# A change to a kernel

A Trainium2 kernel in raw Bass. Each change is traced through the code before it is run; then its result is given, and at the end why.

## The inputs

From the reference program:

~~~python
kernel_name = 'mk_metaformer_d2_conv_nhwc128_r4_13f1d5'
~~~

The reference program's inputs, by name, type and shape:

~~~text
x: float32 [1, 128, 128, 32]
L0_conv_mask: float32 [1, 128, 128]
L0_conv_ln1_w: float32 [32]
L0_conv_ln1_b: float32 [32]
L0_conv_pi_w: float32 [32, 32]
L0_conv_pi_b: float32 [32]
L0_conv_gi_w: float32 [32, 32]
L0_conv_gi_b: float32 [32]
L0_conv_ln2_w: float32 [16]
L0_conv_ln2_b: float32 [16]
L0_conv_po_w: float32 [16, 32]
L0_conv_po_b: float32 [32]
L0_conv_go_w: float32 [16, 32]
L0_conv_go_b: float32 [32]
L0_ffn_W: float32 [32, 32]
L0_ffn_V: float32 [32, 32]
L0_ffn_gamma: float32 [32]
L0_ffn_beta: float32 [32]
L1_conv_mask: float32 [1, 128, 128]
L1_conv_ln_in_w: float32 [32]
L1_conv_ln_in_b: float32 [32]
L1_conv_w_ap: float32 [32, 32]
L1_conv_b_ap: float32 [32]
L1_conv_w_ag: float32 [32, 32]
L1_conv_b_ag: float32 [32]
L1_conv_w_bp: float32 [32, 32]
L1_conv_b_bp: float32 [32]
L1_conv_w_bg: float32 [32, 32]
L1_conv_b_bg: float32 [32]
L1_conv_ln_out_w: float32 [32]
L1_conv_ln_out_b: float32 [32]
L1_conv_w_z: float32 [32, 32]
L1_conv_b_z: float32 [32]
L1_conv_w_g: float32 [32, 32]
L1_conv_b_g: float32 [32]
L1_ffn_router_w: float32 [32, 8]
L1_ffn_router_b: float32 [8]
L1_ffn_expert_w: float32 [8, 32, 32]
L1_ffn_expert_b: float32 [8, 32]
~~~

## The kernel

This version passes the check below. Parts that the changes do not touch are left out, as marked.

~~~python
from contextlib import ExitStack
import concourse.bass as bass
from concourse import mybir
ALU = mybir.AluOpType
ACT = mybir.ActivationFunctionType
AX = mybir.AxisListType
F32 = mybir.dt.float32
BF16 = mybir.dt.bfloat16
I32 = mybir.dt.int32
P = 128
C = 32
D2 = C // 2
S = P // C
TILES = P // S
GROUP = 4
GROUPS = TILES // GROUP
BANK = 512
EXPERTS = 8
CHUNK = 16
NCHUNKS = P * P // CHUNK
EPS_LN = 1e-5
# ... lines 22 to 31 left out
def build(nc, a, out):
    ctx = ExitStack()
    with ctx:
        def sb(name, shape, dt=F32):
            return ctx.enter_context(nc.sbuf_tensor(name, shape, dt))
        def sem(name):
            return ctx.enter_context(nc.semaphore(name))
        x = sb("x", [P, P, C])
        centred = sb("centred", [P, P * C])
# ... lines 41 to 51 left out
        mean = sb("mean", [P, P])
        var = sb("var", [P, P])
        sd = sb("sd", [P, P])
        rstd = sb("rstd", [P, P])
# ... lines 56 to 58 left out
        y_cm = gated_t[:, 0:C, :]
        ends = sb("ends", [P, 2 * P + 1])
        xd = gated[:, 0:C, :]
        ident = sb("ident", [P, P])
# ... lines 63 to 96 left out
        bst = sb("bst", [P, GROUPS, 6])
# ... lines 98 to 104 left out
        E8 = EXPERTS
# ... lines 106 to 111 left out
        ps = ctx.enter_context(nc.psum_tensor("ps", [P, 8 * BANK], F32))
        def bank(b, n=1):
            return ps[:, b * BANK:(b + n) * BANK]
# ... lines 115 to 117 left out
        ld_a = sem("ld_a")
# ... lines 119 to 148 left out
        s_step = [sem(f"s_step{st}") for st in range(2)]
        s_state = [sem(f"s_state{st}") for st in range(2)]
        r_step = [sem(f"r_step{st}") for st in range(2)]
        r_state = [sem(f"r_state{st}") for st in range(2)]
        ends_kept = sem("ends_kept")
        ends_again = sem("ends_again")
        flag_turned = sem("flag_turned")
        flag_set = sem("flag_set")
        y_turn = sem("y_turn")
        y_added = sem("y_added")
# ... lines 159 to 165 stand in the diff
        bn_act = sem("bn_act")
        bn_done = sem("bn_done")
        bn_var = sem("bn_var")
        block = ctx.enter_context(nc.Block())
        steps = [0]
        def chain(eng, ins):
            steps[0] += 1
            ins.then_inc(dve_step, 1)
            eng.wait_ge(dve_step, steps[0])
        class Norm:
            def __init__(self, name, chans, scale, eps):
                self.chans, self.scale, self.eps = chans, scale, eps
                self.meaned = sem(name + "_meaned")
                self.centred = sem(name + "_centred")
# ... lines 180 to 182 left out
                self.done = sem(name + "_done")
        QUARTERS = 4
        QT = P // QUARTERS
        def tok(t, q, chans):
            v = t.rearrange("p (j c) -> p j c", c=chans)
            return v[:, q * QT:(q + 1) * QT, :]
        def bcast(v, n):
            return v.unsqueeze(2).to_broadcast([P, v.shape[1], n])
        def norm_dve(dve, nm, src, ready, centre=False, meanwhile=None):
            cbuf = centred[:, 0:P * nm.chans]
            sbuf = squares[:, 0:P * nm.chans]
            def second(q):
                dve.wait_ge(nm.squared, q + 1)
                dve.tensor_reduce(var[:, q * QT:(q + 1) * QT], tok(sbuf, q, nm.chans), AX.X,
                                  ALU.add).then_inc(nm.varied, 1)
            for q in range(QUARTERS):
                ready(q)
                cols = slice(q * QT, (q + 1) * QT)
                chain(dve, dve.tensor_reduce(sums[:, cols], src(q), AX.X, ALU.add))
                ins = dve.tensor_scalar(mean[:, cols], sums[:, cols], 1.0 / nm.chans, None, ALU.mult)
                ins.then_inc(nm.meaned, 1)
                if centre:
                    dve.wait_ge(nm.meaned, q + 1)
                    dve.tensor_tensor(tok(cbuf, q, nm.chans), src(q), bcast(mean[:, cols], nm.chans),
                                      ALU.subtract).then_inc(nm.centred, 1)
                if q:
                    second(q - 1)
            second(QUARTERS - 1)
            dve.wait_ge(nm.varied, QUARTERS)
            dve.tensor_scalar(sd[:, :], var[:, :], nm.scale / nm.chans, nm.eps, ALU.mult,
                              ALU.add).then_inc(nm.varied, 1)
            if meanwhile:
                meanwhile()
            dve.wait_ge(nm.rooted, 1)
            chain(dve, dve.reciprocal(rstd2[:, :], var[:, :]))
            chain(dve, dve.tensor_tensor(newton[:, :], rstd2[:, :], rstd2[:, :], ALU.mult))
            chain(dve, dve.scalar_tensor_tensor(newton[:, :], newton[:, :], -0.5, sd[:, :], ALU.mult, ALU.mult))
            dve.scalar_tensor_tensor(rstd[:, :], newton[:, :], 1.5, rstd2[:, :], ALU.add,
                                     ALU.mult).then_inc(nm.done, 1)
            dve.wait_ge(nm.done, 1)
        def norm_pool(pool, nm, src):
            cbuf = centred[:, 0:P * nm.chans]
            for q in range(QUARTERS):
                pool.wait_ge(nm.meaned, q + 1)
                pool.tensor_tensor(tok(cbuf, q, nm.chans), src(q),
                                   bcast(mean[:, q * QT:(q + 1) * QT], nm.chans),
                                   ALU.subtract).then_inc(nm.centred, 1)
        def norm_act(act, nm, meanwhile=None):
            n = QT * nm.chans
            for q in range(QUARTERS):
                act.wait_ge(nm.centred, q + 1)
                act.activation(squares[:, q * n:(q + 1) * n], centred[:, q * n:(q + 1) * n],
                               ACT.Square).then_inc(nm.squared, 1)
            if meanwhile:
                meanwhile()
            act.wait_ge(nm.varied, QUARTERS + 1)
            act.activation(var[:, :], sd[:, :], ACT.Sqrt).then_inc(nm.rooted, 1)
        def quarter(t, q):
            return t[:, q * QT:(q + 1) * QT]
        def take_mean(dve, nm, src, q, ready, centre=False):
            ready(q)
            chain(dve, dve.tensor_reduce(quarter(sums, q), src(q), AX.X, ALU.add))
            dve.tensor_scalar(quarter(mean, q), quarter(sums, q), 1.0 / nm.chans, None,
                              ALU.mult).then_inc(nm.meaned, 1)
            if centre:
                dve.wait_ge(nm.meaned, q + 1)
                dve.tensor_tensor(tok(centred[:, 0:P * nm.chans], q, nm.chans), src(q),
                                  bcast(quarter(mean, q), nm.chans), ALU.subtract).then_inc(nm.centred, 1)
        def take_var(dve, nm, q):
            dve.wait_ge(nm.squared, q + 1)
            chain(dve, dve.tensor_reduce(quarter(var, q), tok(squares[:, 0:P * nm.chans], q, nm.chans), AX.X,
                                         ALU.add))
            dve.tensor_scalar(quarter(sd, q), quarter(var, q), nm.scale / nm.chans, nm.eps, ALU.mult,
                              ALU.add).then_inc(nm.varied, 1)
        def take_rstd(dve, nm, q):
            dve.wait_ge(nm.rooted, q + 1)
            r2, nw = quarter(rstd2, q), quarter(newton, q)
# ... lines 260 to 266 stand in the diff
                    take_mean(dve, nm, src, q, ready)
            if centre:
                for q in range(QUARTERS):
                    take_mean(dve, nm, src, q, ready, True)
            m(0)
            m(1)
# ... lines 273 to 284 stand in the diff
            gate(0, 0, True)
# ... lines 286 to 293 stand in the diff
                    gate(2 * it + b - 2, b, False)
            gate(GROUPS - 2, 0, False)
            gate(GROUPS - 1, 1, False)
        def fused_pool(pool, nm, src, work, centre=False):
            def sub(q):
                if not centre and q < QUARTERS:
                    pool.wait_ge(nm.meaned, q + 1)
                    pool.tensor_tensor(tok(centred[:, 0:P * nm.chans], q, nm.chans), src(q),
                                       bcast(quarter(mean, q), nm.chans), ALU.subtract).then_inc(nm.centred, 1)
            for q in range(QUARTERS):
                sub(q)
            with pool.Fori(0, GROUPS // 2) as it:
                work(2 * it, 0, False)
                work(2 * it + 1, 1, False)
        def fused_act(act, nm, copy, gate, meanwhile=None):
            n = QT * nm.chans
            def square(q):
                if q < QUARTERS:
                    act.wait_ge(nm.centred, q + 1)
                    act.activation(squares[:, q * n:(q + 1) * n], centred[:, q * n:(q + 1) * n],
                                   ACT.Square).then_inc(nm.squared, 1)
            def root(q):
                if q < QUARTERS:
                    act.wait_ge(nm.varied, q + 1)
                    act.activation(quarter(var, q), quarter(sd, q), ACT.Sqrt).then_inc(nm.rooted, 1)
            square(0)
            if meanwhile:
                meanwhile()
# ... lines 322 to 335 left out
            for g in range(4, GROUPS):
                copy(g, g % 2, False)
                gate(g - 1, (g - 1) % 2, False)
            gate(GROUPS - 1, 1, False)
        both = dict(scale=1.0 + EPS_LN, eps=EPS_LN * EPS_C)
# ... lines 341 to 343 left out
        n_c = Norm("nc", C, **both)
        n_z = Norm("nz", C, 1.0, EPS_LN)
        n_d = Norm("nd", C, 1.0, EPS_LN)
        def x_q(q):
            return x[:, q * QT:(q + 1) * QT, :]
        def prod_q(q):
            return prod[:, :].rearrange("p (c j) -> p j c", j=P)[:, q * QT:(q + 1) * QT, :]
# ... lines 351 to 360 left out
        p_a, p_o, p_b, p_c, p_z, p_d = (Proj(n) for n in ("pa", "po", "pb", "pc", "pz", "pd"))
# ... lines 362 to 390 left out
        def nothing(g, s, early):
            pass
        def scale_group(dve, pj, width):
            ntok = 16
            def f(g, s, early):
                if not early:
                    dve.wait_ge(pj.turned, g - 1)
                src = centred[:, 0:P * width].rearrange("p (g t c) -> p g t c", t=ntok, c=width)
                r = rstd[:, :].rearrange("p (g t) -> p g t", t=ntok)
                dst = xn[:, s, :, :].rearrange("p a b -> p (a b)")[:, 0:ntok * width]
                rg = r[:, bass.ds(g, 1), :].rearrange("p a t -> p (a t)")
                dve.tensor_tensor(dst.rearrange("p (t c) -> p t c", c=width),
                                  src[:, bass.ds(g, 1), :, :].rearrange("p a t c -> p (a t) c"),
                                  bcast(rg, width), ALU.mult).then_inc(pj.scaled, 1)
            return f
        def turn_group(pe, pj, tiles=GROUP):
            def f(g, s, early):
# ... lines 408 to 410 left out
                for t in range(tiles):
                    ins = pe.transpose(bank(s)[:, t * P:(t + 1) * P], xn[:, s, t, :], ident[:, :])
                ins.then_inc(pj.turned, 1)
            return f
        def copy_group(act, pj, tiles=GROUP):
# ... lines 416 to 426 left out
        def weights_a():
            return [(lnv[:, 0:1], col(a["L0_conv_ln1_w"])),
                    (raw[0:C, 0:C], a["L0_conv_pi_w"]),
                    (raw[0:C, C:2 * C], a["L0_conv_gi_w"]),
                    (lnv[:, 1:2], col(a["L0_conv_ln1_b"])),
                    (raw[C:C + 1, 0:C], row(a["L0_conv_pi_b"])),
                    (raw[C:C + 1, C:2 * C], row(a["L0_conv_gi_b"]))]
        def weights():
# ... lines 435 to 448 left out
            w.append((raw[0:C, 264:520].rearrange("d (e c) -> d e c", e=EXPERTS),
                      a["L1_ffn_expert_w"].rearrange("e d c -> d e c")))
            w.append((raw[C:C + 1, 264:520], row(a["L1_ffn_expert_b"].rearrange("e c -> (e c)"))))
            w.append((raw[0:C, 520:552], a["L0_ffn_W"]))
            w.append((raw[0:C, 552:584], a["L0_ffn_V"]))
            w.append((raw[0:C, 584:585], col(a["L0_ffn_gamma"])))
            w.append((raw[0:C, 585:586], col(a["L0_ffn_beta"])))
# ... lines 456 to 463 stand in the diff
            sp.dma_start(mask_c[:, :], a["L1_conv_mask"][0]).then_inc(ld_mc, 16)
            for g in range(GROUPS):
                sp.wait_ge(p_d.added, 4 * (g + 1))
                sp.dma_start(out[0, :, 16 * g:16 * g + 16, :], x[:, 16 * g:16 * g + 16, :]).then_inc(stored, 16)
            sp.wait_ge(stored, 16 * GROUPS)
        def split_rows(eng, chained, lo, hi):
            c = slice(lo, hi)
            chained(eng, eng.tensor_copy(b_hi[:, c], b_full[:, c]))
            chained(eng, eng.tensor_tensor(b_rest[:, c], b_full[:, c], b_hi[:, c], ALU.subtract))
            chained(eng, eng.tensor_copy(b_mid[:, c], b_rest[:, c]))
            chained(eng, eng.tensor_tensor(b_rest2[:, c], b_rest[:, c], b_mid[:, c], ALU.subtract))
# ... lines 475 to 477 left out
        def block_diag(eng, dst, src, blk, nb, cols):
            return eng.tensor_tensor(dst, src.unsqueeze(1).to_broadcast([P, nb, cols]),
                                     blk[:, :].unsqueeze(2).to_broadcast([P, nb, cols]), ALU.mult)
        @block.gpsimd
        def _(pool):
# ... lines 483 to 487 left out
            def select(t, w, op, fill, base, mult, pattern):
                v = t[:, :].rearrange("p (a b) -> p a b", b=w) if w else t[:, :]
                return pool.affine_select(out=v, in_=v, compare_op=op, fill=fill, base=base,
                                          pattern=pattern, channel_multiplier=mult)
            pool.memset(blk4[:, :], 1.0)
            pool.memset(blk8[:, :], 1.0)
            pool.memset(ident[:, :], 0.0)
# ... lines 495 to 500 left out
            select(ident, 0, ALU.not_equal, 1.0, 0, 1, [[-1, P]])
# ... lines 502 to 504 left out
            for e in range(EXPERTS):
                pool.memset(rank[:, e:e + 1], float(EXPERTS - e))
            pool.wait_ge(ld_m, 16)
            def mask_gated(pj, msk, chans, per):
                def f(g, s, early):
                    pool.wait_ge(pj.used, per * g + per)
                    m = msk[:, :].rearrange("p (g k) -> p g k", k=16)[:, bass.ds(g, 1), :]
                    v = gated[:, 0:chans, :].rearrange("p o (g k) -> p g o k", k=16)[:, bass.ds(g, 1), :, :]
                    v = v.rearrange("p a o k -> p (a o) k")
                    pool.tensor_tensor(v, v, m.to_broadcast([P, chans, 16]), ALU.mult).then_inc(pj.masked, 1)
                return f
            fused_pool(pool, n_a, x_q, mask_gated(p_a, mask_a, C, 1))
# ... lines 517 to 520 left out
            pool.drain().then_inc(o_built, 1)
            def add_out(pj):
                def f(g, s, early):
                    pool.wait_ge(pj.used, g + 1)
                    v = x[:, :, :].rearrange("p (g t) c -> p g (t c)", t=16)[:, bass.ds(g, 1), :]
                    v = v.rearrange("p a n -> p (a n)")
                    pool.tensor_tensor(v, v, sg[:, s, :], ALU.add).then_inc(pj.added, 1)
                return f
            def mask_and_add(g, s, early):
                pool.wait_ge(p_o.used, g + 1)
                m = mask_a[:, :].rearrange("p (g t) -> p g t", t=16)[:, bass.ds(g, 1), :]
                v = sg[:, s, :].rearrange("p (t o) -> p t o", o=C)
                pool.tensor_tensor(v, v, bcast(m.rearrange("p a t -> p (a t)"), C),
                                   ALU.mult).then_inc(p_o.masked, 1)
                pool.wait_ge(p_o.masked, g + 1)
                add_out(p_o)(g, s, early)
            with pool.Fori(0, GROUPS // 2) as it:
                mask_and_add(2 * it, 0, False)
                mask_and_add(2 * it + 1, 1, False)
            block_diag(pool, w_b[:, :, :], rep_w[:, 520:552], blk4, S, C)
            block_diag(pool, v_b[:, :, :], rep_w[:, 552:584], blk4, S, C).then_inc(wv_built, 1)
            norm_pool(pool, n_b, x_q)
# ... lines 543 to 545 left out
            block_diag(pool, w_g[:, :, :], rep_w[:, 192:224], blk4, S, C)
            block_diag(pool, w_z[:, :, :], rep_w[:, 224:256], blk4, S, C)
            block_diag(pool, w_r[:, :, :], rep_w[:, 256:264], blk4, S, EXPERTS)
            then(pool, block_diag(pool, w_e[:, :, :], rep_w[:, 264:520], blk4, S, EXPERTS * C))
            pool.drain().then_inc(rest_built, 1)
# ... lines 551 to 557 stand in the diff
                mine = m[:, S - POOL_SLOTS:S, :, :]
                pool.wait_ge(weighed, u + 1)
                pool.tensor_tensor(mine[:, :, 0:n, :], mine[:, :, 0:n, :], mine[:, :, n:2 * n, :],
                                   ALU.add).then_inc(halved, 1)
                pool.wait_ge(p_d.used, u + 1)
                for lvl in range(2):
                    pool.wait_ge(halved, 3 * u + lvl + 1)
                    n //= 2
                    pool.tensor_tensor(m[:, :, 0:n, :], m[:, :, 0:n, :], m[:, :, n:2 * n, :],
                                       ALU.add).then_inc(halved, 1)
                pool.wait_ge(halved, 3 * u + 3)
                v = x[:, :, :].rearrange("p (u t) c -> p u t c", t=S)[:, bass.ds(u, 1), :, :]
                v = v.rearrange("p a t c -> p (a t) c")
                pool.tensor_tensor(v, v, m[:, :, 0, :], ALU.add).then_inc(p_d.added, 1)
            with pool.Fori(0, TILES // 2) as it:
                reduce_experts(2 * it, 0)
                reduce_experts(2 * it + 1, 1)
        def flat(t, J):
            return t[:, bass.ds(J, 1), :].rearrange("p a i -> p (a i)") if not isinstance(J, int) else t[:, J, :]
        def sweep_pe(pe, stepped, state, base):
            def summed(st, k, b):
                return bank(2 + 2 * st + b)[:, 0:P]
            def step(st, k, b):
                J = CHUNK * st + k
                pe.matmul(summed(st, k, b), w_bs[:, :], flat(x_cm, J), start=True, stop=False,
                          skip_group_check=True)
                pe.wait_ge(state[st], base + k)
                pe.matmul(summed(st, k, b), v_t[:, :], flat(y_cm, J - 1), start=False, stop=True,
                          skip_group_check=True).then_inc(stepped[st], 1)
            pe.matmul(summed(0, 0, 0), w_bs[:, :], x_cm[:, 0, :], start=True, stop=False,
                      skip_group_check=True)
            pe.matmul(summed(0, 0, 0), v_next[:, :], ends[:, 1:P + 1], start=False, stop=False,
                      skip_group_check=True)
            pe.matmul(summed(0, 0, 0), v_wrap[:, :], ends[:, 0:P], start=False, stop=True,
                      skip_group_check=True).then_inc(stepped[0], 1)
            pe.matmul(summed(1, 0, 0), w_bs[:, :], x_cm[:, CHUNK, :], start=True, stop=False,
# ... lines 594 to 605 stand in the diff
                    act.wait_ge(stepped[st], base + k + 1)
                    act.activation(y_cm[:, CHUNK * st + k, :], bank(2 + 2 * st + k % 2)[:, 0:P],
                                   ACT.Sigmoid, bias=bn[:, 9:10]).then_inc(state[st], 1)
        def keep_ends(dve, signal):
            dve.tensor_copy(ends[:, 1:P + 1], y_cm[:, 2 * CHUNK - 1, :])
            dve.tensor_copy(ends[:, P + 1:2 * P + 1], y_cm[:, CHUNK - 1, :]).then_inc(signal, 1)
        @block.tensor
        def _(pe):
            def repeat(dst, src, lhs, signal=None):
                ins = pe.matmul(dst, lhs, src, start=True, stop=True, skip_group_check=True)
                if signal:
                    ins.then_inc(signal, 1)
            pe.wait_ge(consts, 1)
# ... lines 619 to 658 left out
            pe.wait_ge(p_a.masked, GROUPS)
            for q in range(4):
                for t in range(4):
                    ins = pe.transpose(bank(q)[:, t * P:(t + 1) * P], gated[:, 4 * q + t, :], ident[:, :])
# ... lines 663 to 688 left out
            pe.transpose(bank(6)[:, 0:P], w_b[:, :, :].rearrange("p s c -> p (s c)"), ident[:, :])
            pe.transpose(bank(6)[:, P:2 * P], v_b[:, :, :].rearrange("p s c -> p (s c)"),
                         ident[:, :]).then_inc(wv_turned, 1)
            pe.wait_ge(wv_kept, 1)
            def wx(g, s, early):
# ... lines 694 to 696 left out
                v = x_cm.rearrange("p (g t) i -> p g (t i)", t=GROUP)[:, bass.ds(g, 1), :]
# ... lines 698 to 704 left out
            pe.wait_ge(bn_dve, 3)
            pe.matmul(bank(4)[:, 0:P], w_b[:, :, :].rearrange("p s c -> p (s c)"), diag[:, :],
                      start=True, stop=True).then_inc(bn_pe, 1)
            pe.wait_ge(bn_dve, 4)
# ... lines 709 to 729 stand in the diff
                bias_into(bank(6 + s), "G")
                for t in range(GROUP):
                    ins = pe.matmul(bank(6 + s)[:, t * P:(t + 1) * P], xt[:, s, t, :],
                                    w_g[:, :, :].rearrange("p s c -> p (s c)"), start=False,
                                    stop=(t == 3), skip_group_check=True)
                ins.then_inc(gate_ready, 1)
                for h in range(2):
                    if not (early and s == 0):
                        pe.wait_ge(p_c.used, 2 * g + h - 1)
# ... lines 739 to 745 left out
            groups(pe, turn_group(pe, p_c), project_c)
            pe.wait_ge(p_c.masked, GROUPS)
# ... lines 748 to 757 left out
            for q in range(8):
# ... lines 759 to 761 left out
                for t in range(4):
                    pe.transpose(bank(q % 2)[:, t * P:(t + 1) * P], gated[:, 4 * q + t, :], ident[:, :])
                for t in range(4):
                    ins = pe.transpose(bank(2 + q % 2)[:, t * P:(t + 1) * P], gated[:, C + 4 * q + t, :],
                                       ident[:, :])
# ... lines 767 to 770 left out
            def project_z(g, s, early):
# ... lines 772 to 775 left out
                for t in range(GROUP):
# ... lines 777 to 779 left out
                ins.then_inc(p_z.projected, 1)
            groups(pe, turn_group(pe, p_z), project_z)
            pe.wait_ge(p_z.used, GROUPS)
            for b in range(2):
                bias_into(bank(2 + b), "R")
            def router(g):
                pe.wait_ge(p_d.copied, g + 1)
                for t in range(GROUP):
                    u = GROUP * g + t
                    b = bank(2 + u // 16)
                    n = S * EXPERTS
                    ins = pe.matmul(b[:, (u % 16) * n:(u % 16 + 1) * n], xd[:, u, :],
                                    w_r[:, :, :].rearrange("p s e -> p (s e)"), start=False, stop=True,
                                    skip_group_check=True)
                if g % 2:
                    ins.then_inc(d_logits, 1)
            turn = turn_group(pe, p_d)
            for g in range(GROUPS):
                turn(g, g % 2, g < 2)
                if g:
                    router(g - 1)
            router(GROUPS - 1)
            for u in range(TILES):
# ... lines 803 to 805 left out
                for h in range(2):
                    b = bank(4 + 2 * s + h)
                    bias_into(b, "E")
                    ins = pe.matmul(b, xd[:, u, :],
                                    w_e[:, :, :].rearrange("p s n -> p (s n)")[:, h * BANK:(h + 1) * BANK],
                                    start=False, stop=True, skip_group_check=True)
# ... lines 812 to 818 stand in the diff
                    act.wait_ge(pj.projected, g + 1)
                    if not early:
                        act.wait_ge(gates_free[pj], g - 1)
                    v = bank(2 + 2 * s, 2).rearrange("p (t h n) -> p t h n", h=2, n=nbank)[:, :, 1, :]
# ... lines 823 to 845 left out
            def copy_b(g, s, early):
                act.wait_ge(p_b.turned, g + 1)
                v = x_cm.rearrange("p (g t) i -> p g (t i)", t=GROUP)[:, bass.ds(g, 1), :]
                act.activation(v.rearrange("p a n -> p (a n)"), bank(s), ACT.Copy).then_inc(p_b.copied, 1)
            groups_straight(act, copy_b, nothing)
# ... lines 851 to 853 left out
            sweep_act(act, s_step, s_state, 0)
            act.wait_ge(ends_kept, 1)
            sweep_act(act, s_step, s_state, CHUNK)
            act.wait_ge(flag_set, 1)
            again = act.value_load(flag_i[0:1, 0:1], min_val=0, max_val=1)
            with act.If(again > 0):
# ... lines 860 to 866 stand in the diff
                    act.wait_ge(halves, 2 * g - 2)
                act.activation(xt[:, s, :, :].rearrange("p a b -> p (a b)"), bank(s),
                               ACT.Copy).then_inc(p_c.copied, 1)
            def gates_c(g, s, early):
                act.wait_ge(gate_ready, g + 1)
                v = out_gate[:, :, :].rearrange("p (g t) c -> p g (t c)", t=16)[:, bass.ds(g, 1), :]
                act.activation(v.rearrange("p a n -> p (a n)"), bank(6 + s), ACT.Sigmoid)\
                   .then_inc(gate_kept, 1)
                for h in range(2):
                    act.wait_ge(halves, 2 * g + h + 1)
                    if not (early and s == 0):
                        act.wait_ge(p_c.used, 2 * g + h - 1)
                    v = bank(2 + 2 * h, 2).rearrange("p (t h n) -> p t h n", h=2, n=2 * P)[:, :, 0, :]
                    act.activation(sg[:, h, :].rearrange("p (t n) -> p t n", n=2 * P), v,
                                   ACT.Sigmoid).then_inc(p_c.gates, 1)
            fused_act(act, n_c, copy_c, gates_c)
# ... lines 883 to 893 left out
            fused_act(act, n_z, copy_group(act, p_z), nothing)
            def copy_d(g, s, early):
                act.wait_ge(p_d.turned, g + 1)
                v = xd.rearrange("p (g t) i -> p g (t i)", t=GROUP)[:, bass.ds(g, 1), :]
                act.activation(v.rearrange("p a n -> p (a n)"), bank(s), ACT.Copy).then_inc(p_d.copied, 1)
            fused_act(act, n_d, copy_d, nothing)
            for q in range(QUARTERS):
                act.wait_ge(chosen, STEPS * q + 2)
                act.activation(pr[:, q * QT:(q + 1) * QT, :], lg[:, q * QT:(q + 1) * QT, :],
                               ACT.Exp).then_inc(d_exp, 1)
        @block.vector
        def _(dve):
# ... lines 906 to 912 left out
            chain(dve, dve.memset(lhs_b[0:D2 + 1, 3, :], 1.0))
            def ln_weights(lo, hi, n):
                dve.tensor_copy(lhs_b[0:C, n, :], lnv[:, 2 * n + 1:2 * n + 2].to_broadcast([C, P]))
                return dve.tensor_scalar(raw_s[:, lo:hi], raw[0:C, lo:hi], lnv[:, 2 * n:2 * n + 1], None,
                                         ALU.mult)
            def x_ready(q):
                dve.wait_ge(ld_x[q], 16)
                if q == 1:
                    dve.wait_ge(ld_a, 16 * len(weights_a()))
                    ln_weights(0, 64, 0).then_inc(a_scaled, 1)
            def build_a():
# ... lines 924 to 927 left out
                dve.tensor_scalar(avg4[:, :], bank(7)[:, 0:P], 1.0 / S, None, ALU.mult)
                chain(dve, dve.tensor_copy(b_full[:, 0:64], bank(6)[:, 64:128]))
                split_rows(dve, chain, 0, 64)
                dve.tensor_copy(rows_a[:, :, :, :], rows[:, 0:64].rearrange("p (h o) -> p h o", h=2)
                                .unsqueeze(2).to_broadcast([P, 2, S, C])).then_inc(a_built, 1)
            def gate_a(g, s, early):
# ... lines 934 to 937 left out
                dve.tensor_tensor(o, v, sg[:, s, :].rearrange("p (u s o) -> p u s o", u=4, s=S),
                                  ALU.mult).then_inc(p_a.used, 1)
# ... lines 940 to 952 left out
            def gate_o(g, s, early):
# ... lines 954 to 956 left out
                dve.tensor_tensor(w, v, w, ALU.mult).then_inc(p_o.used, 1)
            fused_dve(dve, n_o, lambda q: t_view[:, q * QT:(q + 1) * QT, :], lambda q: None,
                      scale_group(dve, p_o, D2), gate_o, centre=True)
            def x_added(q):
                dve.wait_ge(p_o.added, 2 * (q + 1))
            norm_dve(dve, n_b, x_q, x_added)
            def scale_b(g, s, early):
                if not early:
                    dve.wait_ge(p_b.turned, g - 1)
                src = centred[:, :].rearrange("p (s g t c) -> p g s t c", s=S, t=GROUP, c=C)
                r = rstd[:, :].rearrange("p (s g t) -> p g s t", s=S, t=GROUP)
                src = src[:, bass.ds(g, 1), :, :, :].rearrange("p a s t c -> p (a s) t c")
                r = r[:, bass.ds(g, 1), :, :].rearrange("p a s t -> p (a s) t")
                dve.tensor_tensor(xn[:, s, :, :].rearrange("p t (s c) -> p s t c", s=S), src,
                                  r.unsqueeze(3).to_broadcast([P, S, GROUP, C]), ALU.mult)\
                   .then_inc(p_b.scaled, 1)
            def stats_b(g, s, early):
                dve.wait_ge(p_b.projected, g + 1)
                dve.bn_stats(bst[:, bass.ds(g, 1), :].rearrange("p a n -> p (a n)"), bank(2 + s)).then_inc(p_b.used, 1)
            groups_ahead(dve, scale_b, stats_b)
            dve.wait_ge(w_kept, 1)
            dve.wait_ge(p_b.used, GROUPS)
            dve.bn_aggr(mv[:, :], bst[:, :, :].rearrange("p g n -> p (g n)")).then_inc(bn_dve, 1)
            dve.wait_ge(bn_pe, 1)
            chain(dve, dve.tensor_copy(bn[:, 0:1], bank(4)[:, 0:1]))
            chain(dve, dve.tensor_tensor(bn[:, 1:2], mv[:, 0:1], bn[:, 0:1], ALU.subtract))
            chain(dve, dve.tensor_tensor(bn[:, 1:2], bn[:, 1:2], bn[:, 1:2], ALU.mult))
            dve.tensor_tensor(bn[:, 2:3], mv[:, 1:2], bn[:, 1:2], ALU.add).then_inc(bn_dve, 1)
            dve.wait_ge(bn_pe, 2)
            dve.tensor_scalar(bn[:, 3:4], bank(4)[:, 0:1], EPS_LN, None, ALU.add).then_inc(bn_var, 1)
            dve.wait_ge(bn_act, 1)
            chain(dve, dve.reciprocal(bn[:, 5:6], bn[:, 4:5]))
            chain(dve, dve.tensor_tensor(bn[:, 6:7], bn[:, 5:6], bn[:, 5:6], ALU.mult))
            chain(dve, dve.scalar_tensor_tensor(bn[:, 6:7], bn[:, 6:7], -0.5, bn[:, 3:4], ALU.mult, ALU.mult))
            chain(dve, dve.scalar_tensor_tensor(bn[:, 7:8], bn[:, 6:7], 1.5, bn[:, 5:6], ALU.add, ALU.mult))
            chain(dve, dve.tensor_tensor(bn[:, 8:9], bn[:, 7:8], rep_w[:, 584:585], ALU.mult))
            dve.tensor_scalar(diag[:, :], ident[:, :], bn[:, 8:9], None, ALU.mult).then_inc(bn_dve, 1)
            chain(dve, dve.tensor_tensor(bn[:, 10:11], bn[:, 0:1], bn[:, 8:9], ALU.mult))
            dve.tensor_tensor(bn[:, 9:10], rep_w[:, 585:586], bn[:, 10:11], ALU.subtract).then_inc(bn_done, 1)
            dve.wait_ge(bn_pe, 3)
            dve.tensor_copy(w_bs[:, :], bank(4)[:, 0:P]).then_inc(bn_dve, 1)
            for st in range(2):
                dve.wait_ge(s_state[st], CHUNK)
            keep_ends(dve, ends_kept)
            for st in range(2):
                dve.wait_ge(s_state[st], 2 * CHUNK)
            dve.tensor_tensor(dif[:, 0:P], y_cm[:, 2 * CHUNK - 1, :], ends[:, 1:P + 1], ALU.subtract)
            chain(dve, dve.tensor_tensor(dif[:, P:2 * P], y_cm[:, CHUNK - 1, :], ends[:, P + 1:2 * P + 1],
                                         ALU.subtract))
# ... lines 1006 to 1008 left out
            chain(dve, dve.tensor_reduce(flag[:, 0:1], bank(6)[0:1, 0:P], AX.X, ALU.max))
            chain(dve, dve.tensor_scalar(flag[:, 1:2], flag[:, 0:1], SAME, None, ALU.is_gt))
            dve.tensor_copy(flag_i[:, :], flag[:, 1:2]).then_inc(flag_set, 1)
            dve.wait_ge(flag_set, 1)
            again = dve.value_load(flag_i[0:1, 0:1], min_val=0, max_val=1)
            with dve.If(again > 0):
                keep_ends(dve, ends_again)
                with dve.Fori(1, NCHUNKS - 2) as n:
# ... lines 1017 to 1031 stand in the diff
                    v = bank(2 + 2 * h, 2).rearrange("p (u h s o) -> p u h s o", u=2, h=2, s=S)[:, :, 1, :, :]
                    o = gated[:, :, :].rearrange("p o (g k) -> p g k o", k=8)[:, bass.ds(2 * g + h, 1), :, :]
# ... lines 1034 to 1040 stand in the diff
                                bank(2 + q % 2)).then_inc(f_copy_v, 1)
            def gate_z(g, s, early):
                dve.wait_ge(p_z.projected, g + 1)
                if not early:
                    dve.wait_ge(p_z.added, g - 1)
                v = out_gate[:, :, :].rearrange("p (g t) c -> p g (t c)", t=16)[:, bass.ds(g, 1), :]
                dve.tensor_tensor(sg[:, s, :], bank(2 + s), v.rearrange("p a n -> p (a n)"),
                                  ALU.mult).then_inc(p_z.used, 1)
# ... lines 1049 to 1055 stand in the diff
                        .rearrange("p a j e -> p (a j) e")
                def small(m):
                    return red[:, m, :].rearrange("p (q j) -> p q j", q=QUARTERS)[:, bass.ds(q, 1), :]\
                        .rearrange("p a j -> p (a j)")
                def each(m):
                    return bcast(small(m), EXPERTS)
                logits = of(bank(2, 2).rearrange("p (j e) -> p j e", e=EXPERTS))
                ranks = rank[:, :].unsqueeze(1).to_broadcast([P, QT, EXPERTS])
                if n == 0:
                    dve.wait_ge(d_logits, q + 1)
                else:
                    dve.wait_ge(chosen, STEPS * q + n)
                if n == 5:
                    dve.wait_ge(d_exp, q + 1)
                if n == 0:
                    ins = dve.tensor_reduce(small(0), logits, AX.X, ALU.max)
                elif n == 1:
                    ins = dve.tensor_tensor(of(lg), logits, each(0), ALU.subtract)
                elif n == 2:
                    ins = dve.scalar_tensor_tensor(of(eq), of(lg), 0.0, ranks, ALU.is_equal, ALU.mult)
                elif n == 3:
                    ins = dve.tensor_reduce(small(1), of(eq), AX.X, ALU.max)
                elif n == 4:
                    ins = dve.tensor_tensor(of(sel1), of(eq), each(1), ALU.is_equal)
                elif n == 5:
                    ins = dve.scalar_tensor_tensor(of(lg), of(sel1), -2.0, of(pr), ALU.mult, ALU.add)
                elif n == 6:
                    ins = dve.tensor_reduce(small(2), of(lg), AX.X, ALU.max)
                elif n == 7:
                    ins = dve.tensor_tensor(of(eq), of(lg), each(2), ALU.is_equal)
                elif n == 8:
                    ins = dve.tensor_tensor(of(eq), of(eq), ranks, ALU.mult)
                elif n == 9:
                    ins = dve.tensor_reduce(small(3), of(eq), AX.X, ALU.max)
                elif n == 10:
                    ins = dve.tensor_tensor(of(sel2), of(eq), each(3), ALU.is_equal)
                elif n == 11:
                    ins = dve.tensor_scalar(small(4), small(2), 1.0, None, ALU.add)
                elif n == 12:
                    ins = dve.reciprocal(small(5), small(4))
                elif n == 13:
                    ins = dve.tensor_tensor(of(sel2), of(sel2), of(pr), ALU.mult)
                elif n == 14:
                    ins = dve.tensor_tensor(of(sel1), of(sel1), of(sel2), ALU.add)
                else:
                    ins = dve.tensor_tensor(of(wgt), of(sel1), each(5), ALU.mult)
                ins.then_inc(chosen, 1)
            def weigh(u, s, early):
                dve.wait_ge(p_d.projected, u + 1)
                if not early:
                    dve.wait_ge(p_d.added, u - 1)
                w = wgt[:, :, :].rearrange("p (u s) e -> p u (s e)", s=S)[:, bass.ds(u, 1), :]
                w = w.rearrange("p a n -> p (a n)")
                dve.tensor_tensor(mixed[:, s, :, :, :].rearrange("p s e c -> p (s e) c"),
                                  bank(4 + 2 * s, 2).rearrange("p (n c) -> p n c", c=C),
                                  w.unsqueeze(2).to_broadcast([P, S * EXPERTS, C]), ALU.mult)\
                   .then_inc(weighed, 1)
            def first_sum(u, s):
                dve.wait_ge(weighed, u + 1)
                m = mixed[:, s, 0:S - POOL_SLOTS, :, :]
                h = EXPERTS // 2
                dve.tensor_tensor(m[:, :, 0:h, :], m[:, :, 0:h, :], m[:, :, h:EXPERTS, :],
                                  ALU.add).then_inc(p_d.used, 1)
            def weigh_quarter(q, first, last):
                for v in range(TILES // QUARTERS):
                    u = TILES // QUARTERS * q + v
# ... lines 1122 to 1129 left out
            dve.wait_ge(chosen, STEPS)
            weigh_quarter(0, True, False)
            with dve.Fori(1, QUARTERS - 1) as q:
                dve.wait_ge(chosen, STEPS * q + STEPS)
                weigh_quarter(q, False, False)
            dve.wait_ge(chosen, STEPS * QUARTERS)
# ... lines 1136 to 1159 left out
~~~

## The check

Each version is built for the chip and then run in the instruction-level simulator with its race detector on. The run must end, and the outputs must be finite and agree with the reference within bounds. A version can fail by a data race, a semaphore race, a deadlock, NaN or inf, wrong values, a read of memory that it has not written, or a refusal by the build. The simulator fills memory that was never written with NaN and refuses most reads of bytes that still belong to an earlier tile. The race detector takes semaphore waits and drains, with what follows from them, as order. Queue order serves between TensorE's matmuls and transposes, except in the row-tile case below; on another engine it does not order a compute instruction's write after an earlier compute instruction's read, whatever the distance. It also counts as data races, when nothing orders them, two engines on one PSUM bank and 32-partition quadrant, reads included; two matmuls from different row tiles of one tiling mode into one bank and quadrant; and two Pool instructions in which different Q7 cores both read or both write the same 16 partitions, the cores being counted from each operand's start partition. A wait on an engine's compute instruction covers its earlier compute instructions. Most reads of SBUF or PSUM bytes last written under another tensor's name are refused, padding included.

## Change 1, to the kernel above

~~~diff
--- before.py
+++ after.py
@@ -159,7 +159,7 @@
         d_logits = sem("d_logits")
         chosen = sem("chosen")
         d_exp = sem("d_exp")
-        y_final = sem("y_final")
+        y_again = sem("y_again")
         halves = sem("halves")
         gate_ready = sem("gate_ready")
         gate_kept = sem("gate_kept")
@@ -260,7 +260,7 @@
             chain(dve, dve.reciprocal(r2, quarter(var, q)))
             chain(dve, dve.tensor_tensor(nw, r2, r2, ALU.mult))
             chain(dve, dve.scalar_tensor_tensor(nw, nw, -0.5, quarter(sd, q), ALU.mult, ALU.mult))
-            chain(dve, dve.scalar_tensor_tensor(quarter(rstd, q), nw, 1.5, r2, ALU.add, ALU.mult))
+            return dve.scalar_tensor_tensor(quarter(rstd, q), nw, 1.5, r2, ALU.add, ALU.mult)
         def fused_dve(dve, nm, src, ready, scale, gate, centre=False, meanwhile=None):
             def m(q):
                 if not centre:
@@ -273,12 +273,12 @@
             take_var(dve, nm, 0)
             if meanwhile:
                 meanwhile()
-            take_rstd(dve, nm, 0)
+            chain(dve, take_rstd(dve, nm, 0))
             scale(0, 0, True)
             scale(1, 1, True)
             take_var(dve, nm, 1)
             m(2)
-            take_rstd(dve, nm, 1)
+            chain(dve, take_rstd(dve, nm, 1))
             scale(2, 0, False)
             m(3)
             take_var(dve, nm, 2)
@@ -286,8 +286,8 @@
             scale(3, 1, False)
             take_var(dve, nm, 3)
             gate(1, 1, True)
-            take_rstd(dve, nm, 2)
-            take_rstd(dve, nm, 3)
+            chain(dve, take_rstd(dve, nm, 2))
+            chain(dve, take_rstd(dve, nm, 3))
             with dve.Fori(2, GROUPS // 2) as it:
                 for b in range(2):
                     scale(2 * it + b, b, False)
@@ -456,8 +456,14 @@
             return w
         @block.sync
         def _(sp):
-            for q in range(QUARTERS):
+            def load_x(q):
                 sp.dma_start(x_q(q), a["x"][0, :, q * QT:(q + 1) * QT, :]).then_inc(ld_x[q], 16)
+            load_x(0)
+            load_x(1)
+            for dst, src in weights_a()[3:]:
+                sp.dma_start(dst, src).then_inc(ld_a, 16)
+            load_x(2)
+            load_x(3)
             sp.dma_start(mask_a[:, :], a["L0_conv_mask"][0]).then_inc(ld_m, 16)
             for dst, src in weights():
                 sp.dma_start(dst, src).then_inc(ld_w, 16)
@@ -551,7 +557,22 @@
             pool.wait_ge(ld_mc, 16)
             fused_pool(pool, n_c, x_q, mask_gated(p_c, mask_c, 2 * C, 2))
             fused_pool(pool, n_z, prod_q, add_out(p_z))
-            fused_pool(pool, n_d, x_q, nothing)
+            def centre_d(q):
+                pool.wait_ge(n_d.meaned, q + 1)
+                pool.tensor_tensor(tok(centred[:, :], q, C), x_q(q), bcast(quarter(mean, q), C),
+                                   ALU.subtract).then_inc(n_d.centred, 1)
+            def scale_d(q):
+                pool.wait_ge(n_d.done, q + 1)
+                for b in range(2):
+                    scale_group(pool, p_d, C)(2 * q + b, b, q == 0)
+            centre_d(0)
+            centre_d(1)
+            scale_d(0)
+            centre_d(2)
+            scale_d(1)
+            centre_d(3)
+            scale_d(2)
+            scale_d(3)
             def reduce_experts(u, s):
                 m = mixed[:, s, :, :, :]
                 n = EXPERTS // 2
@@ -594,12 +615,13 @@
                       skip_group_check=True)
             pe.matmul(summed(1, 0, 0), v_t[:, :], ends[:, P + 1:2 * P + 1], start=False, stop=True,
                       skip_group_check=True).then_inc(stepped[1], 1)
-            step(0, 1, 1)
-            step(1, 1, 1)
-            with pe.Fori(1, CHUNK // 2) as it:
-                for b in range(2):
+            for k in range(1, 4):
+                for st in range(2):
+                    step(st, k, k % 2)
+            with pe.Fori(0, 2) as it:
+                for k in range(6):
                     for st in range(2):
-                        step(st, 2 * it + b, b)
+                        step(st, 6 * it + 4 + k, k % 2)
         def sweep_act(act, stepped, state, base):
             for k in range(CHUNK):
                 for st in range(2):
@@ -709,21 +731,29 @@
             sweep_pe(pe, s_step, s_state, 0)
             pe.wait_ge(ends_kept, 1)
             sweep_pe(pe, s_step, s_state, CHUNK)
+            def turn_y(g):
+                for t in range(GROUP):
+                    ins = pe.transpose(bank(g)[:, t * P:(t + 1) * P], y_cm[:, GROUP * g + t, :], ident[:, :])
+                return ins
+            for st in range(2):
+                pe.wait_ge(s_state[st], 2 * CHUNK)
+            for g in (0, 1, 2):
+                turn_y(g).then_inc(y_turn, 1)
             pe.wait_ge(ends_kept, 2)
             pe.transpose(bank(6)[0:1, 0:P], dmax[:, :], ident[:, :]).then_inc(flag_turned, 1)
+            for g in (3, 4, 5, 7):
+                turn_y(g).then_inc(y_turn, 1)
             pe.wait_ge(flag_set, 1)
             again = pe.value_load(flag_i[0:1, 0:1], min_val=0, max_val=1)
             with pe.If(again > 0):
                 with pe.Fori(0, NCHUNKS - 2) as n:
                     pe.wait_ge(ends_again, n + 1)
                     sweep_pe(pe, r_step, r_state, n * CHUNK)
-            pe.wait_ge(y_final, 1)
-            for g in range(GROUPS):
-                if g >= 4:
-                    pe.wait_ge(y_added, g - 3)
-                for t in range(4):
-                    ins = pe.transpose(bank(4 + g % 4)[:, t * P:(t + 1) * P], y_cm[:, 4 * g + t, :], ident[:, :])
-                ins.then_inc(y_turn, 1)
+                for st in range(2):
+                    pe.wait_ge(r_state[st], (NCHUNKS - 2) * CHUNK)
+                for g in (0, 1, 2, 3, 4, 5, 7):
+                    turn_y(g).then_inc(y_again, 1)
+            turn_y(6).then_inc(y_turn, 1)
             pe.wait_ge(rest_built, 1)
             def project_c(g, s, early):
                 pe.wait_ge(p_c.copied, g + 1)
@@ -812,7 +842,7 @@
                 ins.then_inc(p_d.projected, 1)
         @block.scalar
         def _(act):
-            for dst, src in weights_a():
+            for dst, src in weights_a()[:3]:
                 act.dma_start(dst, src).then_inc(ld_a, 16)
             def gates(pj, nbank):
                 def f(g, s, early):
@@ -860,7 +890,6 @@
                 with act.Fori(0, NCHUNKS - 2) as n:
                     act.wait_ge(ends_again, n + 1)
                     sweep_act(act, r_step, r_state, n * CHUNK)
-            act.drain().then_inc(y_final, 1)
             def copy_c(g, s, early):
                 act.wait_ge(p_c.turned, g + 1)
                 if not early:
@@ -1017,15 +1046,12 @@
                     for st in range(2):
                         dve.wait_ge(r_state[st], n * CHUNK)
                     keep_ends(dve, ends_again)
-            def add_y(g, b):
-                dve.wait_ge(y_turn, g + 1)
-                v = x[:, :, :].rearrange("p (s g t) c -> p g s t c", s=S, t=GROUP)[:, bass.ds(g, 1), :, :, :]
-                v = v.rearrange("p a s t c -> p (a s) t c")
-                dve.tensor_tensor(v, v, bank(4 + b).rearrange("p (t s c) -> p s t c", t=GROUP, s=S),
-                                  ALU.add).then_inc(y_added, 1)
-            with dve.Fori(0, GROUPS // 4) as it:
-                for b in range(4):
-                    add_y(4 * it + b, b)
+                dve.wait_ge(y_again, GROUPS - 1)
+            def add_y(q):
+                dve.wait_ge(y_turn, GROUPS)
+                v = ps[:, :].rearrange("p (k s c) -> p s k c", s=S, c=C)[:, q, :, :]
+                dve.tensor_tensor(x_q(q), x_q(q), v, ALU.add).then_inc(y_added, 1)
+                dve.wait_ge(y_added, q + 1)
             def gate_c(g, s, early):
                 for h in range(2):
                     dve.wait_ge(p_c.gates, 2 * g + h + 1)
@@ -1034,7 +1060,8 @@
                     o = o.rearrange("p a (u s) o -> p (a u) s o", s=S)
                     dve.tensor_tensor(o, v, sg[:, h, :].rearrange("p (u s o) -> p u s o", u=2, s=S),
                                       ALU.mult).then_inc(p_c.used, 1)
-            fused_dve(dve, n_c, x_q, lambda q: dve.wait_ge(y_added, GROUPS), scale_group(dve, p_c, C), gate_c)
+            fused_dve(dve, n_c, x_q, lambda q: q < 2 and add_y(q), scale_group(dve, p_c, C), gate_c,
+                      meanwhile=lambda: (add_y(2), add_y(3)))
             for q in range(8):
                 dve.wait_ge(f_turn, q + 1)
                 dve.tensor_copy(gated_t[:, C + 4 * q:C + 4 * q + 4, :].rearrange("p a b -> p (a b)"),
@@ -1049,7 +1076,22 @@
             fused_dve(dve, n_z, prod_q, lambda q: dve.wait_ge(f_kept, 8), scale_group(dve, p_z, C), gate_z)
             def z_added(q):
                 dve.wait_ge(p_z.added, 2 * (q + 1))
-            fused_dve(dve, n_d, x_q, z_added, scale_group(dve, p_d, C), nothing)
+            def mean_d(q):
+                take_mean(dve, n_d, x_q, q, z_added)
+            def rstd_d(q):
+                take_rstd(dve, n_d, q).then_inc(n_d.done, 1)
+            mean_d(0)
+            mean_d(1)
+            take_var(dve, n_d, 0)
+            rstd_d(0)
+            mean_d(2)
+            take_var(dve, n_d, 1)
+            rstd_d(1)
+            mean_d(3)
+            take_var(dve, n_d, 2)
+            take_var(dve, n_d, 3)
+            rstd_d(2)
+            rstd_d(3)
             def choose(q, n):
                 def of(t):
                     return t.rearrange("p (q j) e -> p q j e", q=QUARTERS)[:, bass.ds(q, 1), :, :]\
~~~

### Trace

1. The diff in order:
   - `y_final` becomes `y_again`.
   - `take_rstd` returns its last instruction. The four calls in `fused_dve` wrap it in `chain`.
   - SP issues x quarters 0 and 1, then `weights_a()[3:]`, then quarters 2 and 3. ACT keeps `[:3]`. All six weight loads raise `ld_a`.
   - Pool gets `centre_d` and `scale_d` in place of `fused_pool(n_d)`. They touch `centred`, `xn`, `rstd`, `n_d.done`, `p_d.scaled`.
   - `sweep_pe` unrolls k=1..3, then runs two trips of six.
   - PE's `turn_y` uses one bank per group, banks 0 to 7, with `y_turn` and `y_again`.
   - ACT loses its drain.
   - DVE's `add_y(q)` reads all eight banks. `n_c` gets a `meanwhile`.
   - DVE's n_d phase is written out without scaling.

2. Constants: C=32, S=4, TILES=32, GROUPS=8, QT=32, NCHUNKS=1024. In `fused_dve`, `chain(dve, take_rstd(...))` gives the same instructions and waits as before.

3. Loads. `ld_a` receives 3·16 from ACT and 3·16 from SP. The printed wait is `16 * len(weights_a())` = 96, the whole total, so completion order between the queues is irrelevant. Closed.

4. Sweep. Steps 1, 2, 3 are followed by `6 * it + 4 + k`: 4..9 at it=0 and 10..15 at it=1. That is every k below 16 once, and 6·it+4 is even, so bank parity `k % 2` agrees with ACT's `2 + 2 * st + k % 2`. Is a bank overwritten before ACT has read it? Step 4 starts bank 2 for st=0, last read by activation k=2. Step 3 has already waited for `state >= base+3`, which is that activation. Step 15 stands likewise behind step 14's wait for base+14, activation 13. Closed.

5. `turn_y`. PE waits `s_state[st] >= 32`, so ACT has finished all y_cm writes and all reads of banks 2 to 5. Groups 0, 1, 2 go to banks 0, 1, 2. The flag transpose uses bank 6, then come groups 3, 4, 5, 7. Group 6 uses bank 6 only after `pe.wait_ge(flag_set, 1)`, which follows DVE's flag reduction. Count: 3+4+1 = 8 = GROUPS. If the branch is taken, further sweeps rewrite banks 2 to 5, which nobody has read, and y_cm writes follow `r_step`, hence PE's earlier reads. PE then waits 1022·16 and turns seven groups again, matching `y_again >= GROUPS - 1` = 7. Closed on both paths.

6. `add_y`. `ps` has 4096 columns, (k=32, s=4, c=32). Index q picks s, giving [P,32,32]; k is 4g+t, so it matches tokens 32q..32q+31 of x. A VectorE instruction may have one PSUM input, and x is the only other tensor. Can PE write a bank during `add_y(2)` or `add_y(3)`? Both run in `meanwhile`, before `scale(0, 0, True)`, and each ends with `dve.wait_ge(y_added, q + 1)`. PE's p_c turn needs scaled data, and `project_c` needs `p_c.copied`, which follows that turn. Quarter 2's mean comes after its add. Closed.

7. Pool in n_d. Does `scale_d(q)` see its own `centred` writes? `n_d.done >= q+1` follows DVE's root, ACT's square and hence `n_d.centred`. All operands are SBUF and start at partition 0. Slot reuse: g=2 waits for turned 1, g=3 for turned 2, g=7 for turned 6. Slots 0 and 1 were last turned in p_z, covered by Pool's own waits on `p_z.used` up to 8. Closed.

8. Deadlock in n_d. Pool runs c0 c1 s0 c2 s1 c3 s2 s3; DVE runs m0 m1 v0 r0 m2 v1 r1 m3 v2 v3 r2 r3. s1 needs turned 2. PE performs `turn(0)`, `turn(1)` before `router(0)`, so no ACT copy is required for it. c3 then feeds square 3, v3 and the last roots. The middle of `fused_act` is left out, but any order that served the old DVE sequence has its inputs here: copies 0 and 1 need s0, copies 2 and 3 need s1, and s1 needs no copy. No cycle is visible.

9. The waits that left DVE. The old n_d call passed `scale_group(dve, p_d, C)`, which contains `dve.wait_ge(pj.turned, g - 1)`. At g=7 DVE therefore waited for `p_d.turned >= 6`, the completion of `turn(5)`. PE's loop is `turn(g...)` then `router(g - 1)`, so before `turn(5)` come routers 0 to 3. Those are u=0..15, exactly everything that goes to `bank(2 + u // 16)` = bank 2. The change moves that wait to Pool. Does DVE need it?

10. `choose(0, 0)` reads `logits = of(bank(2, 2)...)`. With 8 experts, quarter 0 is columns 0..255 of bank 2. Its wait is `d_logits >= q + 1` = 1, incremented by `if g % 2` in `router(1)`. After that, `router(2)` and `router(3)` write columns 256..511 of the same bank, on the same partitions. Step n=1 reads the logits again. The columns are disjoint, but the Trainium skill's PSUM page says collisions go by bank and quadrant, with disjoint columns no help.

11. Does some other new wait put routers 2 and 3 before that read? DVE's last waits in n_d are `squared >= 4` and `rooted >= 4`. `squared 4` follows c3 on Pool, which follows s1's wait for turned 2: that covers only `turn(1)`. `rooted 4` follows ACT's `root(3)`. ACT copies 0 to 3 may stand before it; copy 3 needs turned 4, covering PE through `turn(3)` and `router(1)`, not `router(2)`. Copies from 4 on stand in the later loop and need rstd quarter 2, which DVE makes in `rstd_d(2)`. `rstd_d(3)` only increments `n_d.done`. The scaling of groups 4 to 7 by Pool is not awaited by DVE before `choose`.

12. The reverse order is also absent. `turn(3)` and `router(2)` wait on `scaled` and `copied`, neither of which depends on `choose`. So DVE's read of bank 2 and PE's writes in `router(2)` and `router(3)` have no semaphore path either way.

13. Do later quarters matter? Quarter 1's `d_logits >= 2` is `router(3)`, the end of bank 2. The calls of `choose` are left out (within 1122 to 1129 or near), and an extra wait could stand there; the printed wait for n=0 is per quarter. The calls for later quarters plausibly sit among `weigh`, whose `p_d.projected` wait follows all routers. Only the first quarter then leaned on the removed `turned` wait.

14. Weighing. Loads, sweep, transposes, `add_y` and Pool's scaling close. The n_d rewrite takes from DVE the wait that had ordered bank 2's router writes ahead of the first choice. The forecast is a PSUM data race between PE's `router(2)`/`router(3)` and DVE's `choose(0, 0)` and `choose(0, 1)` on bank 2. The remaining doubt is a wait among the unprinted `choose` calls.

Verdict before the run: it fails with a data race (chance of passing: 17 in 100).

### Result

The version failed with a data race.

~~~text
PsumBankConflict: PSUM bank conflict (core 0): DVE READ(ps) and the earlier PE WRITE(ps) both use PSUM bank 2, partitions 0-31, and nothing orders them: the earlier instruction is PE instruction #714 and engine DVE is only synchronized with PE instructions through #710.
Prior Instruction I-1755 :  PE Matmult out=[dt.float32@ps_set+1376:[[4096, 128], [1, 32]]] in=[dt.float32@w_r_set:[[32, 128], [1, 32]], dt.float32@gated_set+1408:[[8192, 128], [1, 128]]] start_tensor_calc=False stop_tensor_calc=True tile_size=(128, 128) tile_position=(0, 0) 
Current Instruction I-3509 : DVE TensorReduce wait:S[d_logits]>=1 out=[dt.float32@red_set:[[1024, 128], [1, 32]]] in=[dt.float32@ps_set+1024:[[4096, 128], [8, 32], [1, 8]]] op=AluOpType.max axis=AxisListType.X  update:S[chosen]++1
~~~

## Trying a fix

Steps 9 to 11 already found this fault: `choose(0, 0)`, waiting `d_logits` >= 1, reads bank 2 at ps+1024 while PE #714 writes ps+1376, and DVE is ordered only through #710. DVE needs a wait that follows every router write; after `rstd_d(3)` one covers banks 2 and 3.

~~~diff
--- before.py
+++ after.py
@@ -1093,4 +1093,5 @@
             rstd_d(2)
             rstd_d(3)
+            dve.wait_ge(d_logits, GROUPS // 2)
             def choose(q, n):
                 def of(t):
~~~

`router` raises `d_logits` at g = 1, 3, 5, 7, so the total is 4 = GROUPS // 2, and the wait covers all writes to banks 2 and 3 and, through PE's turns, Pool's last scaling. No router needs anything from `choose`, and all four roots are served by then, so no cycle arises. The remaining risk is a second fault in the left-out tail or in memory shared under other names. Chance of passing: 88 in 100.

The patched version passed the check.

The run confirms that the added wait removes the conflict; it was not run on a chip. "a wait that follows every router write" asks too much: quarter 0 needs only `router(0)` to `router(3)`, the writers of bank 2, so `d_logits` >= 2 at the same line would order this bank for it. That smaller wait was not run, and it does not cover Pool's last scaling; whether the buffers of `choose` share memory with what that scaling reads stands in left-out lines. `GROUPS // 2` also holds the first choice behind `router(4)` to `router(7)`, giving up that overlap. That it covers Pool's last scaling leans on left-out lines of `turn_group`.

## Why change 1 failed

The rule is bank × quadrant exclusion, from the check and from the Trainium skill's PSUM page; disjoint columns do not lift it. Before the change, the wait for `turned` inside DVE's own `scale_group` kept the first choice behind every router that writes bank 2.

A chip could be harmed where the two accesses overlap in time: the page measured TensorE writes against VectorE reads at disjoint columns raising `PSUM_COLLISION`, with reads mostly wrong. Whether they overlap in this kernel on a chip was not measured.

The trace in hindsight. The forecast was right, by the real cause. Steps 9 to 11 decided it and hold: the lost `turned` >= 6 wait, the shared bank 2, and the limit "through `turn(3)` and `router(1)`, not `router(2)`".

Step 8 and the copies in step 11 rest on the left-out middle of `fused_act`; steps 6 and 12 lean on unprinted lines of `turn_group`; step 13 guesses at the unprinted `choose` calls. The result settles the doubt in step 14 about an unprinted wait before the first choice: none covers `router(2)`. The second read, `choose(0, 1)`, is not named by the message; in the patched version it stands behind the same added wait, since it follows on DVE.

To carry over. When work with its slot-reuse wait moves from one engine to another, list what that wait also ordered for the old engine's later accesses. For PSUM, compare these with every other engine's accesses, reads included, by bank and quadrant, not by column.
